# A change to a kernel

A Trainium2 kernel in raw Bass. Each change is traced through the code before it is run; then its result is given, and at the end why.

## The inputs

From the reference program:

~~~python
kernel_name = 'mk_vit_tower_d1_tok_img768_r4_ff21cc'
~~~

The reference program's inputs, by name, type and shape:

~~~text
x: float32 [32, 3, 96, 96]
L0_tok_ln_weight: float32 [3840]
L0_tok_ln_bias: float32 [3840]
L0_tok_proj_weight: float32 [192, 3840]
L0_tok_proj_bias: float32 [192]
L0_attn_time_decay: float32 [192]
L0_attn_time_first: float32 [192]
L0_attn_mix_k: float32 [192]
L0_attn_mix_v: float32 [192]
L0_attn_mix_r: float32 [192]
L0_attn_Wk: float32 [192, 192]
L0_attn_Wv: float32 [192, 192]
L0_attn_Wr: float32 [192, 192]
L0_attn_Wo: float32 [192, 192]
L0_ffn_gate_weight: float32 [16, 192]
L0_ffn_Wg: float32 [16, 768, 192]
L0_ffn_Wu: float32 [16, 768, 192]
L0_ffn_Wd: float32 [16, 192, 768]
L0_ffn_Ws_g: float32 [384, 192]
L0_ffn_Ws_u: float32 [384, 192]
L0_ffn_Ws_d: float32 [192, 384]
~~~

## The kernel

This version passes the check below. Parts that the changes do not touch are left out, as marked.

~~~python
import concourse.bass as bass
from concourse import mybir
from contextlib import ExitStack
B, CH, HW, PATCH = 32, 3, 96, 16
SEG = (HW // PATCH) ** 2
T = B * SEG
C = 192
CB = C - 128
PD = PATCH * PATCH * 5 * CH
WIN = CH * ((PATCH + 2) ** 2 - 4)
KC = 120
NJ = WIN // KC
NT = T // 128
NS = T // SEG + T // SEG // 2
SA = B
HT = T // 2
E, TOPK = 16, 2
CAP = -(-T // E * TOPK)
HC = CAP // 2
F = 4 * C
FM = F // 128
FS = F * 2 // 4
FSM = FS // 128
XR = C + E
FD = FM * C
WE = 2 * F + FD + F
WSH = 2 * FS + FSM * C + FS
GR = 2 * F + F
SLOTS = 4
SPLITS = 3
YO = 4
XSC = 256.0
WSC = 2048.0
ROUNDS = 15
UPPER = 7
NFULL = WIN // 128
SHORT = 3
ROWS = [128] * NFULL
ROWS.insert(SHORT, WIN - 128 * NFULL)
LN_EPS = 1e-5
NEG = -1e38
def vit_tower_kernel(nc, xwin, wshift, kconst, proj_b, chan, wattn, gate_t, wshared, wexp_gu, wexp_d, wexp_last, out):
# ... lines 43 to 47 left out
    ALU = mybir.AluOpType
    ACT = mybir.ActivationFunctionType
    AX = mybir.AxisListType
    ds = bass.ds
    ctx = ExitStack()
    with ctx:
        def sb(name, shape, dt=fp32):
            return ctx.enter_context(nc.sbuf_tensor(name, shape, dt))
        def sem(name):
            return ctx.enter_context(nc.semaphore(name))
        xrows = nc.dram_tensor("xrows", (T, XR), fp32).ap()
        SL = NS * (SEG + 1)
# ... lines 60 to 65 left out
        KCN = sb("KCN", [128, NJ, 11])
# ... lines 67 to 77 left out
        XW = sb("XW", [128, NT * C])
# ... lines 79 to 89 left out
        WA = sb("WA", [128, 8, C])
        WG = sb("WG", [128, 2, E])
        GZ = sb("GZ", [128, 2, 2, 2 * E])
        WS = sb("WS", [128, WSH])
        ring = sb("ring", [128, 4, WE])
        def slot(R, k):
            return R[:, k * SL:(k + 1) * SL].rearrange("p (s t) -> p s t", s=NS)
        def flat(R, k, n=NS * SEG):
            return R[:, k * SL:k * SL + n]
        xt, dx = flat(R2, 0), flat(R2, 1)
        WM = R2[:, 2 * SL:2 * SL + 8 * C].rearrange("p (m k x c) -> p m k x c", m=2, k=2, x=2)
# ... lines 101 to 107 left out
        yv = yy.rearrange("p (s t) -> p s t", s=NS)
        xt2 = R2[:, 0:2 * T].rearrange("p (k t) -> p k t", k=2)
        o_fs = 2 * T
        sgs = R2[:, o_fs:o_fs + 2 * 384].rearrange("p (b t) -> p b t", b=2)
# ... lines 112 to 120 left out
        def carve(n, dt=None):
            a = R1[:, o[0]:o[0] + n]
            o[0] += n
            return a if dt is None else a.bitcast(dt)
# ... lines 125 to 164 left out
        before = sb("before", [128, 128], bf16)
        tri = sb("tri", [128, 128])
        srow = sb("srow", [HC, 2, 128])
        ids = sb("ids", [HC, 16, 128], f16)
        bdig = sb("bdig", [HC, 18, E], f16)
# ... lines 170 to 173 left out
        ps = ctx.enter_context(nc.psum_tensor("ps", [128, 8, 512], fp32))
# ... lines 175 to 195 left out
        s_b1 = sem("s_b1")
        s_xt2 = sem("s_xt2")
        s_xu = sem("s_xu")
        s_hs = sem("s_hs")
        s_same = sem("s_same")
# ... lines 201 to 243 left out
        s_sc = sem("s_sc")
        s_st = sem("s_st")
        s_srow = sem("s_srow")
        s_rowd = sem("s_rowd")
        s_cnt = sem("s_cnt")
# ... lines 249 to 273 left out
        def units_of(b):
            return units[2 * b + 2:2 * b + 4]
        def digit(b):
            return float(4 ** ((UPPER if b < UPPER else ROUNDS) - 1 - b))
        def cand(b):
            return trial[:, b, :] if b in (0, UPPER) else cands[:, b % 2, :]
        def gate_round(c):
            return (3 * c + 2) // 2
        gap = {(3 * c + 2) // 2 + 1: c for c in range(3 * FSM)}
        parts = {"G": (0, 2 * F), "R": (2 * F, GR), "D": (GR, WE)}
        def tokcol(i):
            return i // 2, 256 * (i % 2)
# ... lines 286 to 290 left out
        def views(s0, s1):
            return (lambda x: x[:, s0:s1, :].rearrange("p s t -> p (s t)"), lambda x: x[:, s0:s1, 1:],
                    lambda x: x[:, s0:s1, 0:SEG])
        def sqcol(i):
            return (6, i) if i < ln_parts[0][1] else (4, 448 + i)
        def block_rows(d, j):
            n = 128 * NFULL
            return d[0:n].rearrange("(p j) w -> p j w", j=NFULL)[:, j - (j > SHORT), :] if j != SHORT else d[n:WIN]
        @block.sync
        def _(sp):
# ... lines 301 to 311 left out
            def weights(e, x):
                c0, c1 = parts[x]
                sp.dma_start(ring[:, e % SLOTS, c0:c1], wexp[x][e]).then_inc(s_we[x][e % SLOTS], 16)
            sp.wait_ge(s_y, 3)
            for e in range(2):
# ... lines 317 to 319 left out
            sp.dma_start(xrows.rearrange("(i p) c -> p i c", p=128)[:, :, 0:C], xn[:]).then_inc(s_rowd, 16)
            sp.wait_ge(s_srow, 1)
            byseg = xrows.rearrange("(s h p) c -> p h s c", s=8, h=2)
            for hh in range(2):
                sp.dma_start(byseg[:, hh, :, C:XR], srow[:, hh].rearrange("p (s e) -> p s e", e=E)).then_inc(s_rowd, 16)
            for e in range(2, SLOTS):
                for x in parts:
# ... lines 327 to 390 left out
            def gather(e):
                for hh in range(2):
                    g.indirect_dma_start(xg[e][:, hh, :], None, xrows,
                                         bass.IndirectOffsetOnAxis(idx[:, 2 * e + hh:2 * e + hh + 1], 0)).then_inc(s_xg[e], 16)
            def scatter(e):
                if e:
                    pool.wait_ge(s_add[0], e * 16)
                    pool.wait_ge(s_add[1], e * 16)
                for hh in range(2):
                    pool.wait_ge(s_yo, 2 * e + hh + 1)
                    g.indirect_dma_start(out, bass.IndirectOffsetOnAxis(idx[:, 2 * e + hh:2 * e + hh + 1], 0),
                                         yo[:, e % YO, hh, :], None, compute_op=ALU.add).then_inc(s_add[hh], 16)
# ... lines 403 to 410 left out
            for e in range(E):
                scatter(e)
                if e + 6 < E:
                    gather(e + 6)
            pool.wait_ge(s_add[0], 16 * E)
            pool.wait_ge(s_add[1], 16 * E)
        @block.scalar
        def _(act):
            a = nc.scalar
            a.preload_act_table_set("natural_log_exp_and_others")
            n = 128 * NFULL
            act.dma_start(chn[:], chan).then_inc(s_ch, 16)
            kf = kconst.rearrange("p j w -> (p j) w")
            act.dma_start(KCN[0:WIN - n, SHORT, :], kf[n:WIN]).then_inc(s_kl, 16)
            act.dma_start(KCN[:, SHORT + 1:NJ, :],
                          kf[0:n].rearrange("(p j) w -> p j w", j=NFULL)[:, SHORT:]).then_inc(s_kl, 16)
            act.dma_start(pbr[:], proj_b).then_inc(s_pb, 16)
            act.wait_ge(s_kc, 16)
            def first_shift(j):
                n = ROWS[j]
                act.wait_ge(s_ws[j], 16)
                if j == SHORT:
                    act.wait_ge(s_kl, 32)
                a.activation(Wc[0:n, j, 0:C], Ws[0:n, j, 0, :], ACT.Copy, scale=KCN[0:n, j, 0:1]).then_inc(s_wf, 1)
            first_shift(0)
            for j in range(NJ):
                if j + 1 < NJ:
                    first_shift(j + 1)
                if j == 1:
                    act.wait_ge(s_ch, 16)
                    a.activation(wdec[:], chn[:, :, 3], ACT.Exp).then_inc(s_w, 1)
                n = ROWS[j]
                act.wait_ge(s_xw[j], 16)
                if j >= 2:
                    act.wait_ge(s_sq, j - 1)
                a.activation(Xq[0:n, j % 2, :], Xs[0:n, j, :], ACT.Square).then_inc(s_xq, 1)
            act.wait_ge(s_wa, 16)
            act.wait_ge(s_om, 1)
            for w, m in enumerate((0, 2)):
                for k in range(2):
                    a.activation(WM[:, w, k, 0, :], WA[:, 4 * k + m, :], ACT.Copy, scale=chn[:, k, m:m + 1])
                    last = a.activation(WM[:, w, k, 1, :], WA[:, 4 * k + m, :], ACT.Copy, scale=onem[:, k, m:m + 1])
            last.then_inc(s_wm, 1)
            act.wait_ge(s_lb, 1)
            a.copy(bsum[:, 0, :], ps[:, 7, 0:C])
            a.copy(bsum[:, 1, :], ps[:, 5, 0:C]).then_inc(s_bs, 1)
            act.wait_ge(s_tok, 1)
            a.copy(csum[:, 0, :], ps[:, 5, 256:256 + C]).then_inc(s_cs, 1)
            a.copy(csum[:, 1, :], ps[:, 7, 256:256 + C]).then_inc(s_cs, 1)
            for n in range(2):
                act.wait_ge(s_tp[0], 4 * n + 4)
                a.copy(xt[:, 512 * n:512 * n + 512], ps[:, n, :])
            act.wait_ge(s_tp[0], NT)
            a.copy(xt[:, 1024:T], ps[:, 2, 0:128]).then_inc(s_xt[0], 1)
            act.wait_ge(s_pad, 2)
            def region(n):
                return ps[:, n % 8, 0:288].rearrange("p (s t) -> p s t", t=SEG)
            def keys_or_values(x, n0, n1):
                for n in range(n0, n1):
                    q = n % 6
                    act.wait_ge(s_proj, n + 1)
                    a.copy(x[:, 8 * q:8 * q + 8, 1:SEG + 1], region(n)).then_inc(s_ev, 1)
            def exponentials(k_):
                q, s0, s1 = groups[k_]
                for k, x in enumerate((aa, bb)):
                    act.wait_ge(s_arg, 2 * k_ + k + 1)
                    a.activation(x[:, s0:s1, 1:], x[:, s0:s1, 1:], ACT.Exp).then_inc(s_exp, 1)
            def logarithms(k_):
                q, s0, s1 = groups[k_]
                act.wait_ge(s_den, k_ + 1)
                a.activation(ld[:, s0:s1, 1:], den[:, s0:s1, 0:SEG], ACT.Ln).then_inc(s_ln, 1)
            def sigmoids(n, k_):
                q, s0, s1 = groups[k_]
                z = zz[:, s0:s1, 1:]
                act.wait_ge(s_zz, n + 1)
                a.activation(gg[:, s0:s1, 1:], z, ACT.Sigmoid, scale=-1.0).then_inc(s_sig, 1)
                a.activation(g1[:, s0:s1, 1:], z, ACT.Sigmoid).then_inc(s_sig, 1)
                a.activation(so[:, s0:s1, 1:], z, ACT.Sigmoid, scale=-1.0, bias=uw[:, q:q + 1]).then_inc(s_sig, 1)
            def receptance(n):
                for p in range(12 + 2 * n, 14 + 2 * n):
                    q = rorder[p - 12] % 6
                    act.wait_ge(s_proj, p + 1)
                    a.activation(er[:, 8 * q:8 * q + 8, 1:SEG + 1], region(rorder[p - 12]), ACT.Sigmoid).then_inc(s_ev, 1)
            keys_or_values(kp, 0, 2)
            exponentials(0)
            keys_or_values(kp, 2, 4)
            exponentials(1)
            keys_or_values(kp, 4, 6)
            keys_or_values(vv, 6, 8)
            logarithms(0)
            exponentials(2)
            for k in (1, 2):
                logarithms(k)
            for n, k_ in enumerate(second):
                sigmoids(n, k_)
                if n == 0:
                    keys_or_values(vv, 8, 12)
                receptance(n)
            def tokens_high(j):
                i0, i1 = ln_parts[j]
                act.wait_ge(s_xn[1], i1)
                a.activation(xhl[:, i0:i1, 0, :], xr[:, i0:i1, :], ACT.Copy, scale=XSC).then_inc(s_xh, 1)
            for n in range(2):
                tokens_high(n)
                act.wait_ge(s_tp[1], 4 * n + 4)
                a.copy(xt2[:, 0, 512 * n:512 * n + 512], ps[:, n, :]).then_inc(s_xt[1], 1)
            act.wait_ge(s_tp[1], NT)
            a.copy(xt2[:, 0, 1024:T], ps[:, 2, 0:128]).then_inc(s_xt[1], 1)
            act.wait_ge(s_sl, 1)
            a.activation(sc, ps[:, 6, 0:CAP], ACT.Sigmoid).then_inc(s_sc, 1)
            act.wait_ge(s_st, 1)
            a.copy(srow[:].rearrange("p h q -> p (h q)"), ps[0:HC, 6, 256:512]).then_inc(s_srow, 1)
            act.wait_ge(s_xt2, 3)
            for n in range(3):
                c0, c1 = 512 * n, min(T, 512 * n + 512)
                last = a.copy(xt2[64:128, 1, c0:c1], ps[0:64, 3 + n, 0:c1 - c0])
            last.then_inc(s_xu, 1)
            def high_part(e, x):
                c0, c1 = parts[x]
                act.wait_ge(s_we[x][e % SLOTS], 16 * (e // SLOTS + 1))
                a.activation(wsplit[:, e % SPLITS, 0, c0:c1], ring[:, e % SLOTS, c0:c1], ACT.Copy,
                             scale=WSC).then_inc(s_hi, 1)
            def high(e):
                for x in "GR":
                    high_part(e, x)
            def count_third(b):
                act.wait_ge(s_cand, b + 1)
                with nc.allow_low_precision(reason="whole numbers up to 144"):
                    a.activation(eq, af, ACT.Sign, bias=cand(b)[:, 4:5], accum_out=cnt[:, 2:3]).then_inc(s_ca, 1)
            third = {b: [c for c in gap.values() if gate_round(c) == b] for b in range(ROUNDS)}
            def shared_gate(c):
                act.wait_ge(s_gu, c + 1)
                if c >= 2:
                    act.wait_ge(s_hs, c - 1)
                a.activation(sgs[:, c % 2, :], ps[:, 2 * (c % 3), 0:384], ACT.Silu).then_inc(s_ssg, 1)
            for b in range(ROUNDS):
                count_third(b)
                for c in third[b]:
                    shared_gate(c)
            ahead = {1: (0, "G"), 2: (0, "R"), 3: (1, "G"), 4: (1, "R")}
            for i in range(NT):
                act.wait_ge(s_dn, i + 1)
                a.copy(h[:, i, :], ps[:, i % 2, 0:C]).then_inc(s_ysh, 1)
                if i in ahead:
                    high_part(*ahead[i])
            def xg_out(e):
                act.wait_ge(s_xgt, e + 1)
                a.copy(xgT[:, e % 2].rearrange("p x k t -> p k x t"),
                       ps[:, 4:6, 0:2 * CAP].rearrange("p k (x t) -> p k x t", x=2)).then_inc(s_xgs, 1)
            def y_out(e):
                act.wait_ge(s_ed, e + 1)
                a.copy(yT[:, e % 2, :], ps[:, 7, 0:2 * CAP]).then_inc(s_yts, 1)
            def gates(e, q):
                act.wait_ge(s_eu, 2 * e + q + 1)
                a.activation(sg[:, 3 * q:3 * q + 3, :], ps[:, q, 0:3 * CAP].rearrange("p (m t) -> p m t", m=3),
                             ACT.Silu, scale=1.0 / (XSC * WSC)).then_inc(s_sg, 1)
            xg_out(0)
            for e in range(E):
                gates(e, 0)
                if e + 2 < E:
                    high(e + 2)
                if e:
                    y_out(e - 1)
                if e + 1 < E:
                    xg_out(e + 1)
                gates(e, 1)
            y_out(E - 1)
        @block.vector
        def _(dve):
            v = nc.vector
            v.memset(first[:], 0.0).then_inc(s_first, 1)
            dve.wait_ge(s_first, 1)
            for gq in range(4):
                last = v.memset(first[32 * gq:32 * gq + 1, :], 1.0)
            last.then_inc(s_first, 1)
            dve.wait_ge(s_kc, 16)
            v.tensor_copy(Wc[:, 0:SHORT, C], KCN[:, 0:SHORT, 10])
            def shifts(j):
                n = ROWS[j]
                dve.wait_ge(s_wf, j + 1)
                if j == SHORT:
                    dve.wait_ge(s_kl, 32)
                    v.tensor_copy(Wc[0:n, j, C:C + 1], KCN[0:n, j, 10:11])
                    v.tensor_copy(Wc[:, j + 1:NJ, C], KCN[:, j + 1:NJ, 10])
                for s in range(1, 5):
                    if s > 1:
                        dve.wait_ge(s_acc, 3 * j + s - 1)
                    v.scalar_tensor_tensor(Wc[0:n, j, 0:C], Ws[0:n, j, s, :], KCN[0:n, j, s:s + 1], Wc[0:n, j, 0:C],
                                           ALU.mult, ALU.add).then_inc(s_acc if s < 4 else s_wc, 1)
            def squares_sum(j):
                n = ROWS[j]
                dve.wait_ge(s_xq, j + 1)
                if j == 0:
                    v.tensor_scalar(sqs, Xq[:, 0, :], KCN[:, 0, 10:11], None, ALU.mult).then_inc(s_sq, 1)
                else:
                    dve.wait_ge(s_sq, j)
                    v.scalar_tensor_tensor(sqs[0:n], Xq[0:n, j % 2, :], KCN[0:n, j, 10:11], sqs[0:n], ALU.mult,
                                           ALU.add).then_inc(s_sq, 1)
            shifts(0)
            for j in range(NJ):
                if j + 1 < NJ:
                    shifts(j + 1)
                squares_sum(j)
            v.memset(small[:], 0.0).then_inc(s_sgn, 1)
            v.memset(cnt[:, 3:4], 126.0)
            dve.wait_ge(s_sgn, 1)
            v.memset(small[:, 8:12], 1.0)
            v.memset(small[:, 12:13], -1.0).then_inc(s_sgn, 1)
            dve.wait_ge(s_ch, 16)
            v.tensor_scalar(onem[:], chn[:, :, 0:3], -1.0, 1.0, ALU.mult, ALU.add).then_inc(s_om, 1)
            v.tensor_scalar(mix1[:], chn[:, :, 0:3], -1.0, None, ALU.add).then_inc(s_om, 1)
            dve.wait_ge(s_w, 1)
            v.tensor_tensor(uw[:], chn[:, :, 4], wdec[:], ALU.subtract).then_inc(s_om, 1)
            dve.wait_ge(s_pad, 1)
            for q, (s0, s1) in enumerate(((0, SA), (SA, NS))):
                v.tensor_scalar(wp[:, s0:s1, 1:], wp[:, s0:s1, 1:], wdec[:, q:q + 1], None, ALU.subtract).then_inc(s_wp, 1)
            dve.wait_ge(s_const, 1)
            v.tensor_reduce(emask[:], ident[:].rearrange("p (a e) -> p e a", e=E), AX.X, ALU.add).then_inc(s_same, 1)
            v.tensor_reduce(rmask[:], ident[:].rearrange("p (h a e) -> p e h a", h=2, a=4), AX.X, ALU.add)
            v.tensor_reduce(amask[:], ident[:].rearrange("p (h a e) -> p a h e", h=2, a=4), AX.XY, ALU.add).then_inc(s_mask, 1)
            v.tensor_tensor(fold[:], ident[:, 0:64], ident[:, 64:128], ALU.add).then_inc(s_mask, 1)
            dve.wait_ge(s_same, 1)
            v.tensor_copy(same[:].rearrange("p (s e) -> p s e", e=E), emask[:].unsqueeze(1).to_broadcast([128, 8, E])).then_inc(s_same, 1)
            dve.wait_ge(s_same, 2)
            dve.wait_ge(s_const, 2)
            v.tensor_tensor(before[:], same[:], tri[:], ALU.mult).then_inc(s_mask, 1)
            def means(k):
                dve.wait_ge(s_tok, 2 + k)
                if k == 0:
                    v.tensor_scalar(nmu[:, 0:4].rearrange("p (a b) -> p a b", b=2),
                                    ps[:, 0:2, :].rearrange("p a (b c) -> p a b c", b=2)[:, :, :, C], -1.0 / PD, None,
                                    ALU.mult).then_inc(s_b, 1)
                else:
                    v.tensor_scalar(nmu[:, 4:8].rearrange("p (a b) -> p a b", b=2),
                                    ps[:, 2:4, :].rearrange("p a (b c) -> p a b c", b=2)[:, :, :, C], -1.0 / PD, None, ALU.mult)
                    v.tensor_scalar(nmu[:, 8:9], ps[:, 4, C:C + 1], -1.0 / PD, None, ALU.mult).then_inc(s_b, 1)
                i0, i1 = ln_parts[k]
                dve.wait_ge(s_b, 2 * k + 1)
                v.tensor_tensor(musq[:, i0:i1], nmu[:, i0:i1], nmu[:, i0:i1], ALU.mult).then_inc(s_b, 1)
                dve.wait_ge(s_b, 2 * k + 2)
                sb_, sc_ = sqcol(i0)
                v.scalar_tensor_tensor(ex2[:, i0:i1], ps[:, sb_, sc_:sc_ + i1 - i0], 1.0 / PD, musq[:, i0:i1], ALU.mult,
                                       ALU.subtract).then_inc(s_var[0], 1)
            def centre(k):
                if k == 0:
                    dve.wait_ge(s_cs, 2)
                for i in range(*ln_parts[k]):
                    b, c = tokcol(i)
                    v.scalar_tensor_tensor(h[:, i, :], csum[:, 0, :], nmu[:, i:i + 1], ps[:, b, c:c + C],
                                           ALU.mult, ALU.add).then_inc(s_h0, 1)
            def scaled(j):
                dve.wait_ge(s_rs[0], j + 1)
                for i in range(*ln_parts[j]):
                    dve.wait_ge(s_h0, i + 1)
                    v.scalar_tensor_tensor(h[:, i, :], h[:, i, :], rstd0[:, i:i + 1], csum[:, 1, :],
                                           ALU.mult, ALU.add).then_inc(s_scaled, 1)
# ... lines 667 to 671 left out
            def tile_stats(k, i):
                v.bn_stats(bst[:, i, :], h[:, i, :]).then_inc(s_bn, 1)
            def aggregate(k, i0, i1):
                for i in range(i0, i1):
                    dve.wait_ge(s_bn, NT * (k - 1) + i + 1)
                    last = v.bn_aggr(bag[:, i, :], bst[:, i, :])
                last.then_inc(s_var[k], 1)
            def normalise(k, r, j):
                dve.wait_ge(s_rs[k], j + 1)
                dve.wait_ge(s_var[k], j + 1)
                for i in range(*ln_parts[j]):
                    v.tensor_scalar(xn[:, i, :] if k == 1 else xr[:, i, 0:C], h[:, i, :], bag[:, i, 0:1], r[:, i:i + 1],
                                    ALU.subtract, ALU.mult).then_inc(s_xn[k - 1], 1)
# ... lines 685 to 707 left out
            dve.wait_ge(s_om, 2)
            for q, (c0, c1) in enumerate(((0, T), (T, T + HT))):
                v.scalar_tensor_tensor(xv[:, c0:c1], dx[:, c0:c1], mix1[:, q, 1:2], xt[:, c0:c1],
                                       ALU.mult, ALU.add).then_inc(s_mix, 1)
            u = [0]
            def done(ins):
                u[0] += 1
                ins.then_inc(s_v, 1)
                return u[0]
            def decays(k_):
                q, s0, s1 = groups[k_]
                fl, cur, prev = views(s0, s1)
                dve.wait_ge(s_ev, 2 * k_ + 2)
                n_mm = done(v.tensor_tensor_scan(fl(mm), fl(wp), fl(kp), NEG, ALU.add, ALU.max))
                dve.wait_ge(s_v, n_mm)
                n_zz = done(v.scalar_tensor_tensor(cur(zz), prev(mm), wp[:, s0, 1:2], cur(kp), ALU.add, ALU.subtract))
                dve.wait_ge(s_v, n_zz)
                v.tensor_scalar(cur(aa), cur(zz), 0.0, None, ALU.min).then_inc(s_arg, 1)
                v.tensor_scalar(cur(bb), cur(zz), -1.0, 0.0, ALU.mult, ALU.min).then_inc(s_arg, 1)
            def weights_sum(k_):
                q, s0, s1 = groups[k_]
                fl, cur, prev = views(s0, s1)
                dve.wait_ge(s_exp, 2 * k_ + 2)
                v.tensor_tensor_scan(fl(den), fl(aa), fl(bb), 0.0, ALU.mult, ALU.add).then_inc(s_den, 1)
            def odds(k_):
                q, s0, s1 = groups[k_]
                fl, cur, prev = views(s0, s1)
                dve.wait_ge(s_ln, k_ + 1)
                v.tensor_tensor(cur(zz), cur(zz), cur(ld), ALU.add).then_inc(s_zz, 1)
# ... lines 737 to 783 left out
            def tokens_rest(j):
                i0, i1 = ln_parts[j]
                dve.wait_ge(s_xh, j + 1)
                v.scalar_tensor_tensor(xhl[:, i0:i1, 1, :], xr[:, i0:i1, :], XSC, xhl[:, i0:i1, 0, :],
                                       ALU.mult, ALU.subtract).then_inc(s_xl16, 1)
            for n in range(2):
                dve.wait_ge(s_tp[1], 4 * n + 4)
                v.tensor_copy(xt2[0:64, 1, 512 * n:512 * n + 512], ps[0:64, 3 + n, :]).then_inc(s_xt2, 1)
                if n == 0:
                    tokens_rest(0)
            dve.wait_ge(s_tp[1], NT)
            v.tensor_copy(xt2[0:64, 1, 1024:T], ps[0:64, 5, 0:128]).then_inc(s_xt2, 1)
            tokens_rest(1)
            r = [0]
            def rs(ins):
                r[0] += 1
                ins.then_inc(s_r, 1)
                dve.wait_ge(s_r, r[0])
# ... lines 802 to 805 left out
            def upper_half():
                rs(v.tensor_scalar(ai, sc.bitcast(i32), 16, None, ALU.logical_shift_right))
                v.tensor_copy(y, ai).then_inc(s_cand, 1)
                dve.wait_ge(s_cand, 1)
            def lower_half():
                rs(v.tensor_scalar(ai, sc.bitcast(i32), 0xFFFF, None, ALU.bitwise_and))
                rs(v.tensor_copy(low16, ai))
            def within_upper():
                rs(v.tensor_scalar(y, y, cands[:, UPPER % 2, 0:1], 1.0, ALU.subtract, ALU.min))
                rs(v.tensor_scalar(y, y, -1.0, 65536.0, ALU.max, ALU.mult))
                v.tensor_tensor(y, y, low16, ALU.add).then_inc(s_cand, 1)
                dve.wait_ge(s_cand, UPPER + 1)
            def count(b):
                for c, to in enumerate((scr, gt)):
                    last = v.tensor_scalar(to, y, cand(b)[:, c + 1:c + 2], None, ALU.is_ge, ALU.add, accum_out=cnt[:, c:c + 1])
                last.then_inc(s_cnt, 1)
# ... lines 822 to 837 left out
            def shared_up(c):
                n, m = c // FSM, c % FSM
                dve.wait_ge(s_ssg, c + 1)
                v.tensor_tensor(hsT[:, n, m, :], ps[:, 2 * (c % 3) + 1, 0:384], sgs[:, c % 2, :], ALU.mult).then_inc(s_hs, 1)
            def rank_above():
                thr = cands[:, ROUNDS % 2, 0:1]
                v.tensor_scalar(gt, y, thr, None, ALU.is_gt, ALU.add, accum_out=cnt[:, 0:1])
                dve.wait_ge(s_ca, ROUNDS)
                v.tensor_scalar(eq, y, thr, None, ALU.is_equal, ALU.add, accum_out=cnt[:, 1:2]).then_inc(s_cnt, 1)
                dve.wait_ge(s_cnt, ROUNDS + 1)
                rs(v.tensor_tensor_scan(cum, zc, eq, 0.0, ALU.mult, ALU.add))
            def rank_chosen():
                dve.wait_ge(s_rp, 1)
                rs(v.tensor_scalar(small[:, 0:1], ps[:, 7, 260:261], -1.0, float(CAP), ALU.mult, ALU.add))
                rs(v.scalar_tensor_tensor(eq, cum, small[:, 0:1], eq, ALU.is_le, ALU.mult))
                rs(v.tensor_tensor_scan(cum, gt, eq, 0.0, ALU.add, ALU.add))
                v.tensor_copy(cnt[:, 0:1], cum[:, CAP - 1:CAP]).then_inc(s_cnt, 1)
                rs(v.tensor_tensor(gt, gt, eq, ALU.add))
            def place():
                dve.wait_ge(s_rp, 2)
                rs(v.tensor_copy(small[:, 2:3], ps[:, 7, 262:263]))
                rs(v.scalar_tensor_tensor(slt, cum, small[:, 2:3], gt, ALU.add, ALU.mult))
                rs(v.tensor_scalar(ai, slt, 1.0 / 18, -9.5 / 18, ALU.mult, ALU.add))
                rs(v.tensor_copy(af, ai))
                v.scalar_tensor_tensor(bf, af, -18.0, slt, ALU.mult, ALU.add).then_inc(s_cnt, 1)
# ... lines 863 to 885 left out
            for hh in range(2):
                g8 = slice(8 * hh, 8 * hh + 8)
                v.tensor_tensor(B1[:, g8, :].rearrange("p g (b e) -> p g b e", e=E),
                                digit[:, 1, g8].unsqueeze(2).to_broadcast([HC, 8, 18, E]),
                                bdig[:].unsqueeze(1).to_broadcast([HC, 8, 18, E]), ALU.is_equal).then_inc(s_b1, 1)
            dve.wait_ge(s_rp, 4)
            dve.wait_ge(s_mask, 3)
            rs(v.tensor_tensor(Ld.rearrange("p (b e) -> p b e", e=E), ps[:, 6, 0:E * 18].rearrange("p (b e) -> p b e", e=E),
                               emask[:].unsqueeze(1).to_broadcast([128, 18, E]), ALU.mult))
            rs(v.tensor_reduce(L1, Ld.rearrange("p (b e) -> p b e", e=E), AX.X, ALU.add))
            v.tensor_tensor(Lr.rearrange("p (a b) -> p a b", a=4), L1.unsqueeze(1).to_broadcast([128, 4, 18]),
                            amask[:].unsqueeze(2).to_broadcast([128, 4, 18]), ALU.mult).then_inc(s_cnt, 1)
            dve.wait_ge(s_rp, 5)
            v.tensor_copy(idx[:], ps[0:HC, 7, 320:320 + 2 * E]).then_inc(s_idx, 1)
            def outputs(e):
                dve.wait_ge(s_yt, e + 1)
                if e >= YO:
                    dve.wait_ge(s_add[0], (e - YO + 1) * 16)
                    dve.wait_ge(s_add[1], (e - YO + 1) * 16)
                for hh in range(2):
                    v.tensor_scalar(yo[:, e % YO, hh, :], ps[0:HC, 6, 256 * hh:256 * hh + C],
                                    xg[e][:, hh, C + e:C + e + 1], None, ALU.mult).then_inc(s_yo, 1)
            def low(e, x):
                c0, c1 = parts[x]
                dve.wait_ge(s_hi, 2 * e + 1 + (x == "R"))
                v.scalar_tensor_tensor(wsplit[:, e % SPLITS, 1, c0:c1], ring[:, e % SLOTS, c0:c1], WSC,
                                       wsplit[:, e % SPLITS, 0, c0:c1], ALU.mult, ALU.subtract).then_inc(s_lo, 1)
            def hidden(e, q):
                dve.wait_ge(s_sg, 2 * e + q + 1)
                if e >= 2:
                    dve.wait_ge(s_ed, e - 1)
                v.scalar_tensor_tensor(hT[:, e % 2, 3 * q:3 * q + 3, :], ps[:, 2 + q, 0:3 * CAP].rearrange("p (m t) -> p m t", m=3),
                                       1.0 / (XSC * WSC), sg[:, 3 * q:3 * q + 3, :], ALU.mult, ALU.mult).then_inc(s_h, 1)
            dve.wait_ge(s_go, 1)
            for x in "GR":
                low(0, x)
            for x in "GR":
                low(1, x)
            for e in range(E):
                hidden(e, 0)
                if 0 < e < E - 1:
                    for x in "GR":
                        low(e + 1, x)
                if e:
                    outputs(e - 1)
                hidden(e, 1)
            outputs(E - 1)
        @block.tensor
        def _(pe):
            t = nc.tensor
            pe.wait_ge(s_ones, 1)
            fill = ones[:].bitcast(bf16)
            def keep_busy(bank, n):
                for _ in range(n):
                    t.matmul(ps[:, bank, 0:256], fill[:, 0:128], fill, start=True, stop=True)
            keep_busy(6, 20)
            pe.wait_ge(s_kc, 16)
            sums = [0, 0]
            def row_sum(w, lhs, rhs, total):
                gq = sums[w] % 4
                last = t.matmul(ps[32 * gq:32 * gq + 32, 7 - 2 * w, 0:C], lhs, rhs, start=(sums[w] < 4),
                                stop=(sums[w] >= total - 4), skip_group_check=True)
                sums[w] += 1
                return last
            def bias_sums(j):
                n = ROWS[j]
                pe.wait_ge(s_ws[j], 16)
                for s in range(5):
                    row_sum(0, KCN[0:n, j, 5 + s:6 + s].to_broadcast([n, 32]), Ws[0:n, j, s, :], 5 * NJ)
            def weight_sums(j):
                n = ROWS[j]
                pe.wait_ge(s_wc, j + 1)
                return row_sum(1, ones[0:n, 0:32], Wc[0:n, j, 0:C], NJ)
            def main(j, i):
                b, c = tokcol(i)
                t.matmul(ps[:, b, c:c + C + 1], Xs[0:ROWS[j], j, 128 * i:128 * i + 128], Wc[0:ROWS[j], j, :],
                         start=(j == 0 and c == 0), stop=(j == NJ - 1), skip_group_check=True)
            def channel_sums():
                pe.wait_ge(s_bs, 1)
                pe.wait_ge(s_first, 2)
                pe.wait_ge(s_pb, 16)
                t.matmul(ps[:, 5, 256:256 + C], first[:], bsum[:, 1, :], start=True, stop=True, skip_group_check=True)
                t.matmul(ps[:, 7, 256:256 + C], first[:], bsum[:, 0, :], start=True, stop=False, skip_group_check=True)
                t.matmul(ps[:, 7, 256:256 + C], ones[0:1, :], pbr[0:1, :], start=False, stop=True,
                         skip_group_check=True).then_inc(s_tok, 1)
            bias_sums(0)
            for s in range(1, 4):
                pe.wait_ge(s_acc, s)
                keep_busy(6, 3)
            for j in range(NJ):
                n = ROWS[j]
                pe.wait_ge(s_wc, j + 1)
                if j == SHORT:
                    pe.wait_ge(s_kl, 32)
                if j % 2:
                    for k in range(j, min(j + 2, NJ)):
                        bias_sums(k)
                    weight_sums(j - 1)
                    last = weight_sums(j)
                if j == NJ - 1:
                    last.then_inc(s_lb, 1)
                pe.wait_ge(s_xw[j], 16)
                if j < NJ - 2:
                    for i in range(NT):
                        main(j, i)
            pe.wait_ge(s_sq, NJ)
            for i0, i1 in ln_parts:
                for i in range(i0, i1):
                    for j in (NJ - 2, NJ - 1):
                        main(j, i)
                    if i == 2:
                        channel_sums()
                    sb_, sc_ = sqcol(i)
                    last = t.matmul(ps[:, sb_, sc_:sc_ + 1], sqs[:, 128 * i:128 * i + 128], ones[:, 0:1],
                                    start=(i == 0), stop=True, skip_group_check=True)
                last.then_inc(s_tok, 1)
            for k in range(4, NT):
                pe.wait_ge(s_h0, k + 1)
                keep_busy(5, 2)
            for i0, i1 in ln_parts:
                for i in range(i0, i1):
                    pe.wait_ge(s_scaled, i + 1)
                    keep_busy(5, 2)
                for i in range(i0, i1):
                    pe.wait_ge(s_bn, i + 1)
                    keep_busy(5, 2)
            keep_busy(5, 6)
            for i in range(NT):
                if i == 0:
                    pe.wait_ge(s_const, 1)
                pe.wait_ge(s_xn[0], i + 1)
                t.transpose(ps[:, i // 4, 128 * (i % 4):128 * (i % 4) + 128], xn[:, i, 0:128], ident[:])
                last = t.transpose(ps[0:64, 3 + i // 4, 128 * (i % 4):128 * (i % 4) + 128], xn[:, i, 128:C], ident[:])
                last.then_inc(s_tp[0], 1)
            keep_busy(7, 6)
            pe.wait_ge(s_wm, 1)
            pe.wait_ge(s_xt[0], 1)
            def by_segment(x):
                return x.rearrange("p (s t) -> p s t", t=SEG)
            def terms(m, o_, p0, p1, c0, c1, c):
                if m == 1:
                    return [(o_, WA[p0:p1, 1 if p1 - p0 == 128 else 5, c0:c1], xv[p0:p1, c:c + 288])]
                W = WM[p0:p1, m // 2, 0 if p1 - p0 == 128 else 1]
                x = xt[p0:p1, c:c + 288]
                return [(o_, W[:, 0, c0:c1], x),
                        (by_segment(o_)[:, :, 1:], W[:, 1, c0:c1], by_segment(x)[:, :, 0:SEG - 1])]
            def products(ts, begin, end):
                for y, (o_, w_, x) in enumerate(ts):
                    last = t.matmul(o_, w_, x, start=(begin and y == 0), stop=(end and y == len(ts) - 1),
                                    skip_group_check=True)
                return last
            for p, n in enumerate(tuple(range(0, 12, 2)) + rorder[::2]):
                m, q = n // 6, n % 6
                if n >= 8:
                    pe.wait_ge(s_ev, n - 6)
                if p == 3:
                    pe.wait_ge(s_mix, 4)
                low, high = ps[:, n % 8, 0:288], ps[:, n % 8 + 1, 0:288]
                if q < 4:
                    hf = q // 2
                    for k, o_ in enumerate((low, high)):
                        products(terms(m, o_, 0, 128, 0, 128, 288 * (q + k)), True, False)
                    if p == 0:
                        pe.wait_ge(s_xl, 1)
                    for k, o_ in enumerate((low, high)):
                        products(terms(m, o_, 64 * hf, 64 * hf + 64, 0, 128, T + 288 * k), False, True).then_inc(s_proj, 1)
                else:
                    for k, o_ in enumerate((low, high)):
                        for hf in range(2):
                            products(terms(m, o_[64 * hf:64 * hf + 64], 0, 128, 128, C, HT * hf + 288 * k), True, False)
                        for hf in range(2):
                            last = products(terms(m, o_[64 * hf:64 * hf + 64], 64 * hf, 64 * hf + 64, 128, C, T + 288 * k),
                                            False, True)
                        last.then_inc(s_proj, 1)
            pe.wait_ge(s_ev, 18)
            def main_channels(i, first):
                b, c = tokcol(i)
                return t.matmul(ps[:, b, c:c + C], yA[:, 128 * i:128 * i + 128], WA[:, 3, :],
                                start=(first and c == 0), stop=not first, skip_group_check=True)
            whole = HT // 128
            pe.wait_ge(s_y, 1)
            for i in range(whole):
                main_channels(i, True)
            pe.wait_ge(s_y, 2)
            for i in range(NT):
                b, c = tokcol(i)
                pieces = ([(0, 128, 0, 128 * i)] if i < 4 else [(0, 64, 0, 512), (64, 128, 64, 0)] if i == 4
                          else [(0, 128, 64, 128 * i - HT)])
                for p0, p1, k0, c0 in pieces:
                    last = t.matmul(ps[p0:p1, b, c:c + C], yB[k0:k0 + 64, c0:c0 + p1 - p0], WA[k0:k0 + 64, 7, :],
                                    start=(i >= whole and c == 0), stop=(i < whole), skip_group_check=True)
                if i < whole:
                    last.then_inc(s_at, 1)
            pe.wait_ge(s_y, 3)
            for i in range(whole, NT):
                main_channels(i, False).then_inc(s_at, 1)
            for i in range(4, NT):
                pe.wait_ge(s_res, i + 1)
                keep_busy(7, 2)
                pe.wait_ge(s_bn, NT + i + 1)
                keep_busy(7, 2)
            pe.wait_ge(s_var[2], 2)
            keep_busy(7, 2)
            for i in range(NT):
                pe.wait_ge(s_xn[1], i + 1)
                c = 128 * (i % 4)
                t.transpose(ps[:, i // 4, c:c + 128], xr[:, i, 0:128], ident[:])
                t.transpose(ps[0:64, 3 + i // 4, c:c + 128], xr[:, i, 128:C], ident[:]).then_inc(s_tp[1], 1)
            pe.wait_ge(s_gz, 1)
            for w, (k1, done) in enumerate(((128, s_xt[1]), (64, s_xt2))):
                for s in (0, 2, 4, 6, 1, 3, 5, 7):
                    o_ = ps[32 * (s // 2):32 * (s // 2) + 32, 6, 0:CAP]
                    pe.wait_ge(done, (CAP * (s + 1) - 1) // 512 + 1)
                    last = t.matmul(o_, GZ[0:k1, w, s % 2, :], xt2[0:k1, w, CAP * s:CAP * s + CAP],
                                    start=(w == 0 and s % 2 == 0), stop=(w == 1 and s % 2 == 1), skip_group_check=True)
            last.then_inc(s_sl, 1)
            pe.wait_ge(s_wsh, 16)
            def hidden_unit(c, part):
                n, m = c // FSM, c % FSM
                xc = slice(384 * n, 384 * n + 384)
                gate, up_ = ps[:, 2 * (c % 3), 0:384], ps[:, 2 * (c % 3) + 1, 0:384]
                if part == 0:
                    if c >= 3:
                        pe.wait_ge(s_hs, c - 2)
                    t.matmul(gate, WS[:, 128 * m:128 * m + 128], xt2[:, 0, xc], start=True, stop=False)
                elif part == 1:
                    t.matmul(up_, WS[:, FS + 128 * m:FS + 128 * m + 128], xt2[:, 0, xc], start=True, stop=False)
                else:
                    c0 = 2 * FS + FSM * C + 128 * m
                    if c == 0:
                        pe.wait_ge(s_xu, 1)
                    t.matmul(gate, WS[0:64, c0:c0 + 128], xt2[0:64, 1, xc], start=False, stop=True)
                    t.matmul(up_, WS[64:128, c0:c0 + 128], xt2[64:128, 1, xc], start=False, stop=True).then_inc(s_gu, 1)
            def shared_out(i):
                n, k = i // 3, i % 3
                pe.wait_ge(s_hs, FSM * (n + 1))
                if i >= 2:
                    pe.wait_ge(s_ysh, i - 1)
                for m in range(FSM):
                    c = 2 * FS + C * m
                    t.matmul(ps[:, i % 2, 0:C], hsT[:, n, m, 128 * k:128 * k + 128], WS[:, c:c + C], start=(m == 0), stop=False)
                t.matmul(ps[:, i % 2, 0:C], ident[:], h[:, i, :], start=False, stop=True).then_inc(s_dn, 1)
            def total(b):
                pe.wait_ge(s_cnt, b + 1)
                pe.wait_ge(s_ca, b + 1)
                t.matmul(ps[:, 7, 256:259], same[:], cnt[:, 0:3], start=True, stop=False, skip_group_check=True)
                t.matmul(ps[:, 7, 258:259], same[:], cnt[:, 3:4], start=False, stop=True,
                         skip_group_check=True).then_inc(s_tot, 1)
            def above():
                pe.wait_ge(s_cnt, ROUNDS + 1)
                t.matmul(ps[:, 7, 260:261], same[:], cnt[:, 0:1], start=True, stop=False)
                t.matmul(ps[:, 7, 260:261], before[:], cnt[:, 1:2], start=False, stop=True).then_inc(s_rp, 1)
            for c, part in units[0:2]:
                hidden_unit(c, part)
            pe.wait_ge(s_sc, 1)
            for hh in range(2):
                last = t.transpose(ps[0:HC, 6, 256 + 128 * hh:256 + 128 * hh + 128], sc[:, HC * hh:HC * hh + HC], ident[:])
            last.then_inc(s_st, 1)
            pe.wait_ge(s_mask, 3)
            for b in range(ROUNDS):
                total(b)
                for c, part in units_of(b):
                    hidden_unit(c, part)
                if b >= ROUNDS - 2:
                    pe.wait_ge(s_hs, 7)
                    shared_out(b - ROUNDS + 2)
            above()
            pe.wait_ge(s_cnt, ROUNDS + 2)
            t.matmul(ps[:, 7, 262:263], before[:], cnt[:, 0:1], start=True, stop=True).then_inc(s_rp, 1)
            shared_out(2)
            pe.wait_ge(s_cnt, ROUNDS + 3)
            for d, x in enumerate((af, bf)):
                for hh in range(2):
                    last = t.transpose(ps[0:HC, 6, 256 * d + 128 * hh:256 * d + 128 * hh + 128],
                                       x[:, HC * hh:HC * hh + HC], ident[:])
            last.then_inc(s_rp, 1)
            for i in range(3, 6):
                shared_out(i)
            for g_ in range(16):
                pe.wait_ge(s_a1, 1)
                pe.wait_ge(s_b1, g_ // 8 + 1)
                last = t.matmul(ps[:, 6, 0:E * 18], A1[:, g_, :], B1[:, g_, :], start=(g_ == 0), stop=(g_ == 15))
            last.then_inc(s_rp, 1)
            pe.wait_ge(s_hs, 9)
            keep_busy(2, 8)
            pe.wait_ge(s_cnt, ROUNDS + 4)
            t.matmul(ps[0:HC, 7, 320:320 + 2 * E], Lr, rmask[:].rearrange("p e h -> p (e h)"), start=True,
                     stop=True).then_inc(s_rp, 1)
            for i in range(6, NT):
                shared_out(i)
            def xg_in(e):
                pe.wait_ge(s_xg[e], 32)
                for hh in range(2):
                    rows16 = xg[e][:, hh, 0:C].bitcast(f16)
                    for x in range(2):
                        o_ = CAP * x + HC * hh
                        t.matmul(ps[:, 4, o_:o_ + HC], rows16[:, C * x:C * x + 128], id16[:], start=True, stop=True)
                for hh in range(2):
                    rows16 = xg[e][:, hh, 0:C].bitcast(f16)
                    for x in range(2):
                        o_ = CAP * x + HC * hh
                        for p in (0, 64):
                            last = t.matmul(ps[p:p + 64, 5, o_:o_ + HC], rows16[:, C * x + 128:C * x + C], id16[:],
                                            start=True, stop=True)
                last.then_inc(s_xgt, 1)
            def up(e, q):
                W = wsplit[:, e % SPLITS]
                if q == 0:
                    pe.wait_ge(s_lo, 2 * e + 2)
                    pe.wait_ge(s_xgs, e + 1)
                if e:
                    pe.wait_ge(s_h, 2 * (e - 1) + q + 1)
                x = xgT[:, e % 2]
                terms = ((0, 0), (0, 1), (1, 0))
                for u in range(2):
                    if e and q and u:
                        rows(e - 1)
                    for m in range(3):
                        c = F * u + 128 * (3 * q + m)
                        for y, (wx, xx) in enumerate(terms):
                            t.matmul(ps[:, 2 * u + q, CAP * m:CAP * m + CAP], W[:, wx, c:c + 128], x[:, xx, 0, :],
                                     start=(m == 0 and y == 0), stop=False, skip_group_check=True)
                for m in range(3):
                    c = 2 * F + 128 * (3 * q + m)
                    for y, (wx, xx) in enumerate(terms):
                        for u in range(2):
                            p = 64 * u
                            last = t.matmul(ps[:, 2 * u + q, CAP * m:CAP * m + CAP], W[p:p + 64, wx, c:c + 128],
                                            x[p:p + 64, xx, 1, :], start=False, stop=(y == 2), skip_group_check=True)
                last.then_inc(s_eu, 1)
            def down(e):
                W = ring[:, e % SLOTS, :]
                pe.wait_ge(s_we["D"][e % SLOTS], 16 * (e // SLOTS + 1))
                pe.wait_ge(s_h, 2 * e + 1)
                if e:
                    pe.wait_ge(s_yts, e)
                for m in range(FM):
                    if m == FM // 2:
                        pe.wait_ge(s_h, 2 * e + 2)
                    c = GR + C * m
                    t.matmul(ps[:, 7, 0:CAP], W[:, c:c + 128], hT[:, e % 2, m, :], start=(m == 0), stop=(m == FM - 1),
# ... lines 1227 to 1233 left out
            def rows(e):
                pe.wait_ge(s_yts, e + 1)
                if e:
                    pe.wait_ge(s_yo, 2 * e)
                for hh in range(2):
                    c, o_ = HC * hh, 256 * hh
                    t.transpose(ps[0:HC, 6, o_:o_ + 128], yT[:, e % 2, c:c + HC], ident[:])
                    last = t.matmul(ps[0:HC, 6, o_ + 128:o_ + C], yT[:, e % 2, CAP + c:CAP + c + HC], fold[:], start=True, stop=True)
                last.then_inc(s_yt, 1)
# ... lines 1243 to 1254 left out
def kernel(**inputs):
# ... lines 1256 to 1271 left out
    def in_window(a):
        w = a.reshape(PATCH, PATCH, 5, CH, -1)
        full = _np.zeros((5, CH, W2, W2, w.shape[-1]), a.dtype)
        for s, (r, c) in enumerate(places):
            full[s, :, r:r + PATCH, c:c + PATCH] = w[:, :, s].transpose(2, 0, 1, 3)
        return full[:, pc, pr, pw].reshape(5, NJ, KC, -1).transpose(2, 1, 0, 3)
# ... lines 1278 to 1291 left out
    def ffn(g, u, d):
        g, u, d = (_np.swapaxes(x, -1, -2) for x in (g, u, d))
        d = d.reshape(d.shape[:-2] + (-1, 128, C))
        d = _np.swapaxes(d, -3, -2).reshape(d.shape[:-3] + (128, -1))
        low = _np.concatenate([g[..., 128:, :], u[..., 128:, :]], axis=-2)
        return _np.concatenate([g[..., :128, :], u[..., :128, :], d, low], axis=-1)
# ... lines 1298 to 1304 left out
    for name, a in given.items():
        a = _np.ascontiguousarray(a)
        arrays[f"in_{name}"] = a
        args.append(nc.dram_tensor(f"in_{name}", a.shape, _mybir.dt.from_np(a.dtype), kind="ExternalInput").ap())
    args.append(nc.dram_tensor("out_h", (T, C), _mybir.dt.float32, kind="ExternalOutput").ap())
# ... lines 1310 to 1313 left out
~~~

## The check

Each version is built for the chip and then run in the instruction-level simulator with its race detector on. The run must end, and the outputs must be finite and agree with the reference within bounds. A version can fail by a data race, a semaphore race, a deadlock, NaN or inf, wrong values, a read of memory that it has not written, or a refusal by the build. The simulator fills memory that was never written with NaN and refuses most reads of bytes that still belong to an earlier tile.

## Change 1, to the kernel above

~~~diff
--- before.py
+++ after.py
@@ -518,13 +518,13 @@
             a.copy(xt2[:, 0, 1024:T], ps[:, 2, 0:128]).then_inc(s_xt[1], 1)
             act.wait_ge(s_sl, 1)
             a.activation(sc, ps[:, 6, 0:CAP], ACT.Sigmoid).then_inc(s_sc, 1)
-            act.wait_ge(s_st, 1)
-            a.copy(srow[:].rearrange("p h q -> p (h q)"), ps[0:HC, 6, 256:512]).then_inc(s_srow, 1)
-            act.wait_ge(s_xt2, 3)
-            for n in range(3):
+            def other_half(n):
+                act.wait_ge(s_xt2, n + 1)
                 c0, c1 = 512 * n, min(T, 512 * n + 512)
-                last = a.copy(xt2[64:128, 1, c0:c1], ps[0:64, 3 + n, 0:c1 - c0])
-            last.then_inc(s_xu, 1)
+                a.copy(xt2[64:128, 1, c0:c1], ps[0:64, 3 + n, 0:c1 - c0]).then_inc(s_xu, 1)
+            def score_rows():
+                act.wait_ge(s_st, 1)
+                a.copy(srow[:].rearrange("p h q -> p (h q)"), ps[0:HC, 6, 256:512]).then_inc(s_srow, 1)
             def high_part(e, x):
                 c0, c1 = parts[x]
                 act.wait_ge(s_we[x][e % SLOTS], 16 * (e // SLOTS + 1))
@@ -543,10 +543,18 @@
                 if c >= 2:
                     act.wait_ge(s_hs, c - 1)
                 a.activation(sgs[:, c % 2, :], ps[:, 2 * (c % 3), 0:384], ACT.Silu).then_inc(s_ssg, 1)
+            other_half(0)
             for b in range(ROUNDS):
                 count_third(b)
+                if b == 0:
+                    a.preload_act_table_set("silu_and_others")
+                if b == 1:
+                    other_half(1)
+                    other_half(2)
                 for c in third[b]:
                     shared_gate(c)
+                if b == 1:
+                    score_rows()
             ahead = {1: (0, "G"), 2: (0, "R"), 3: (1, "G"), 4: (1, "R")}
             for i in range(NT):
                 act.wait_ge(s_dn, i + 1)
@@ -993,7 +1001,7 @@
                 for i in range(i0, i1):
                     for j in (NJ - 2, NJ - 1):
                         main(j, i)
-                    if i == 2:
+                    if i == 3:
                         channel_sums()
                     sb_, sc_ = sqcol(i)
                     last = t.matmul(ps[:, sb_, sc_:sc_ + 1], sqs[:, 128 * i:128 * i + 128], ones[:, 0:1],
@@ -1105,6 +1113,8 @@
                 xc = slice(384 * n, 384 * n + 384)
                 gate, up_ = ps[:, 2 * (c % 3), 0:384], ps[:, 2 * (c % 3) + 1, 0:384]
                 if part == 0:
+                    if c == 2:
+                        pe.wait_ge(s_xu, 3)
                     if c >= 3:
                         pe.wait_ge(s_hs, c - 2)
                     t.matmul(gate, WS[:, 128 * m:128 * m + 128], xt2[:, 0, xc], start=True, stop=False)
@@ -1112,8 +1122,8 @@
                     t.matmul(up_, WS[:, FS + 128 * m:FS + 128 * m + 128], xt2[:, 0, xc], start=True, stop=False)
                 else:
                     c0 = 2 * FS + FSM * C + 128 * m
-                    if c == 0:
-                        pe.wait_ge(s_xu, 1)
+                    if m == 0:
+                        pe.wait_ge(s_xu, n + 1)
                     t.matmul(gate, WS[0:64, c0:c0 + 128], xt2[0:64, 1, xc], start=False, stop=True)
                     t.matmul(up_, WS[64:128, c0:c0 + 128], xt2[64:128, 1, xc], start=False, stop=True).then_inc(s_gu, 1)
             def shared_out(i):
~~~

### Trace

1. The diff, in order.
 - ACT after `sc`: `other_half(n)` (waits `s_xt2 >= n+1`, copies bank 3+n to `xt2[64:128, 1]`, increments `s_xu` each time) replaces one loop with a single increment. `score_rows()` (waits `s_st`, reads bank 6, writes `srow`) becomes a function.
 - ACT rounds: `other_half(0)` before the loop, a preload of the silu set at b == 0, `other_half(1)` and `(2)` in b == 1 before the gates, `score_rows()` after them.
 - PE: `channel_sums()` moves from i == 2 to i == 3 (banks 5 and 7, `s_tok`).
 - PE `hidden_unit` part 0: `s_xu >= 3` at c == 2.
 - PE `hidden_unit` part 2: `s_xu >= n+1` at m == 0, formerly `>= 1` at c == 0.

2. Constants: T = 1152, NT = 9, CAP = 144, HC = 72, FSM = 3, ROUNDS = 15. `gate_round`: c=0→1, 1→2, 2→4, 3→5, 8→13. The definition of `units` is left out. `units[0:2]` run ahead and round b takes indices 2b+2 and 2b+3. With three parts per c in order, part 2 of c has index 3c+2, in round 3c//2, and its gate comes in round 3c//2+1, which matches `gate_round`. So round 0 holds (0,2),(1,0), round 1 holds (1,1),(1,2), round 2 holds (2,0),(2,1).

3. Does PE read halves of `xt2` not yet copied? Part 2 reads `xt2[64:128, 1, xc]`, xc = 384n to 384n+384. For n=0, columns 0..383 lie in chunk 0 (0..511): `s_xu >= 1` suffices. For n=1, columns 384..767 need chunks 0 and 1: `>= 2`. For n=2, columns 768..1151 need chunks 1 and 2: `>= 3`. The wait sits at m == 0, the first c of each n, and PE issues in order, so m=1,2 follow it. While c=0 and 1 read columns below 384, ACT writes columns 512..1151, which are disjoint. The lower half `xt2[0:64, 1]` comes from DVE; the GZ matmuls already waited for `s_xt2` up to (144*8-1)//512+1 = 3.

4. Can a hidden unit overwrite a bank still to be copied? c uses banks 2(c%3) and 2(c%3)+1. c=0 takes 0 and 1, whose token copies are covered by the GZ waits on `s_xt[1]` up to 3. c=1 takes 2 and 3. Bank 3 is source of `other_half(0)`; its first write is (1,1), after (0,2), where m == 0 and n == 0 waits for `s_xu >= 1`. That closes bank 3. c=2 takes 4 and 5, sources of the other copies, and part 0 waits for `s_xu >= 3` before its first write. Bank 5 is written by part 1, later in the same queue. c=3 returns to 0 and 1 with its `s_hs` wait; c=4 reaches bank 3 later still.

5. Is there a bank collision during the deferred copies? At round 1 ACT reads banks 4 and 5. PE may be in (0,2) through (1,2) and `total`, that is banks 0 to 3 and 7, and stops before (2,0). DVE's reads of banks 4 and 5 ended before `s_xt2` reached 3; ACT waits for 2 and 3. `other_half(0)` on bank 3 waits for `s_xt2 >= 1`, and the transposes into bank 3 ended before `sc`, since `s_sl` follows them.

6. Does the moved `score_rows` read bank 6 too late? PE fills columns 256:512 after `s_sc`. Its next bank 6 writes are the transposes of `af` and `bf`, after fifteen `total(b)`, the last of which waits for `s_ca >= 15`. ACT issues `score_rows` after `count_third(1)` and before `count_third(2)`; the Trainium skill's PSUM page calls the ScalarE queue strict FIFO. The copy therefore precedes the fifteenth increment. The printed `total`, hidden units and `shared_up` never touch bank 6. DVE lines 822 to 837 are left out; nothing printed places them in bank 6. `srow` is its own tensor, written before `s_srow`.

7. Can the later `s_srow` block anyone? Sync stands at `s_srow >= 1` and afterwards issues row DMAs and weights. PE needs `s_wsh` before `units[0:2]`, which precede the `sc` transposes; in the old order `s_srow` depended on those same transposes, so the WS load cannot lie behind `s_srow`. High parts start at i = 1 of the `for i in range(NT)` loop, after the rounds.

8. Is there a cycle in the rounds? ACT: `other_half(0)` needs only DVE's first copy. `count_third(0)` needs `s_cand` 1, from `sc`. PE transposes `sc`, then `total(0)` needs `s_cnt` 1 and `s_ca` 1, then (0,2) needs `s_xu` 1, already given. ACT at b=1 needs `s_cand` 2, which follows `total(0)`, not the units. Its copies need `s_xt2` 2 and 3, issued by DVE before its counting; `tokens_rest` needs `s_xh` 1 and 2, issued by ACT before `sc`. `shared_gate(0)` needs `s_gu` 1 from (0,2) in round 0. `s_st` was given earlier. PE at (2,0) needs `s_xu` 3, given before ACT's gate 0. No cycle.

9. Are the `s_xu` increments fit for the waits? All three are from ACT in order, never cleared, and thresholds 1, 2, 3 match their positions. No other printed line waits on it.

10. Does the table preload change results? It sits after the first Sign. The skill's ScalarE page says cheap functions are filler in every set and that a back-end pass puts a load before each activation that needs one. So Sign and Copy stay right, and Silu needs no later switch. Whether the set name is accepted is not printed; its form matches the accepted `natural_log_exp_and_others`.

11. Does `channel_sums` at i == 3 still run in the first part? `means(0)` takes banks 0:2, tiles 0 to 3, and `nmu[:, 0:4]`, so `ln_parts[0]` is (0, 4) and i = 3 is its last tile. `channel_sums` gives `s_tok` 1, then the square-sum matmul of i = 3 gives 2. ACT waits for 1, DVE for 2 and 3, unchanged.

12. Does its bank use collide there? It writes banks 5 and 7 after `s_bs`, which ends ACT's `bsum` reads. `main(j, 3)` is in bank 1 and the square sums in bank 6. Later tiles use banks 2 to 4 while ACT copies `csum` from 5 and 7. `keep_busy(5, 2)` waits for `s_h0 >= 5`, reached after `centre(0)` waited for `s_cs` 2. `start=True` clears bits of banks 5 and 7 only, whose row sums are complete.

13. Forecast: every moved access traced has an ordering edge. The riskiest is the round 1 read of banks 4 and 5 beside hidden units already in flight, closed by `pe.wait_ge(s_xu, 3)` at c == 2. Residual doubt rests on the set name and left-out aliases. A pass is expected.

Verdict before the run: it passes the check (chance of passing: 90 in 100).

### Result

The version passed the check. It also gave the right result on a Trainium2 chip.

## Why change 1 passed

A near version failed with a data race:

~~~text
PsumBankConflict: PSUM bank conflict (core 0): Activation READ(ps) and the earlier PE WRITE(ps) both use PSUM bank 5, partitions 0-31, and nothing orders them: the earlier instruction is PE instruction #410 and engine Activation is only synchronized with PE instructions through #406.
Prior Instruction I-2369 :  PE Matmult out=[dt.float32@ps_set+2560:[[4096, 128], [1, 384]]] in=[dt.float32@R2_set:[[8880, 128], [1, 384]], dt.float32@WS_set+640:[[1728, 128], [1, 128]]] start_tensor_calc=True stop_tensor_calc=False tile_size=(128, 128) tile_position=(0, 0) 
[cut]
~~~

From that version to this one:

~~~diff
--- before.py
+++ after.py
@@ -551,10 +551,9 @@
                 if b == 1:
                     other_half(1)
+                    other_half(2)
                 for c in third[b]:
                     shared_gate(c)
                 if b == 1:
                     score_rows()
-                if b == 2:
-                    other_half(2)
             ahead = {1: (0, "G"), 2: (0, "R"), 3: (1, "G"), 4: (1, "R")}
             for i in range(NT):
@@ -1115,4 +1114,6 @@
                 gate, up_ = ps[:, 2 * (c % 3), 0:384], ps[:, 2 * (c % 3) + 1, 0:384]
                 if part == 0:
+                    if c == 2:
+                        pe.wait_ge(s_xu, 3)
                     if c >= 3:
                         pe.wait_ge(s_hs, c - 2)
~~~

The easiest place to break was PSUM bank 5. `other_half(2)` reads `ps[0:64, 5, ...]`, and hidden unit c = 2 uses banks 2(c % 3) = 4 and 5. `s_xt2` orders the copy after DVE, and nothing in that wait holds PE back. The line `if c == 2: pe.wait_ge(s_xu, 3)`, before the unit's first matmul, closes it; so does the move of `other_half(2)` to round 1, ahead of `count_third(2)`, whose `s_ca` increment `total(2)` waits for. All three copies have then completed, so bank 4 (source of `other_half(1)`) is covered as well.

The near version lacked that wait and issued `other_half(2)` in round 2. Its message names an Activation read and PE instruction #410, a matmul with start set that reads `R2_set` and writes `ps_set` from element offset 2560. With 4096 elements per partition, offset 2560 is 5 * 512, so bank 5. Weights at `WS_set+640` match `FS + 128 * m` with FS = 384, m = 2: the up matmul of c = 2. The printed part of the message does not show the Activation instruction, but in the printed code `other_half(2)` is the only ACT read of bank 5 in the rounds; the `bsum` and `csum` copies come long before and `xg_out` after. Activation was synchronized with PE only through #406.

The rule, one ordering between two engines on a bank and quadrant, comes from the message and from the PSUM page.

The trace in hindsight. The forecast was right. Step 4 decided it: it named banks 4 and 5 for c = 2 and the `s_xu >= 3` wait before their first write; step 13 chose the same place as riskiest. Step 5 supplied the matching read side. Step 2 inferred the order of `units`, and step 6 assumed that left-out DVE lines leave bank 6 alone; steps 10 and 13 left the set name open. The result settles that the set name is accepted and that no left-out line makes a race in this run.

To carry over. When a PSUM evacuation is deferred into a stretch where TensorE reuses the banks, compute each unit's banks, and check that a wait before the first write, not only before the first read of the copied data, covers every deferred copy.
